# A change to a kernel

A Trainium2 kernel in raw Bass. Each change is traced through the code before it is run; then its result is given, and at the end why.

## The inputs

The reference program's inputs, by name, type and shape:

~~~text
x: float32 [8, 512, 512]
ctx_1024: float32 [8, 77, 512]
L0_ffn_w1: float32 [2048, 512]
L0_ffn_b1: float32 [2048]
L0_ffn_w2: float32 [512, 2048]
L0_ffn_b2: float32 [512]
~~~

## The kernel

This version passes the check below. Parts that the changes do not touch are left out, as marked.

~~~python
import concourse.bass as bass
from concourse import mybir
from concourse.alu_op_type import AluOpType as ALU
from contextlib import ExitStack
ACT = mybir.ActivationFunctionType
AX = mybir.AxisListType.X
F32 = mybir.dt.float32
BF16 = mybir.dt.bfloat16
P = 128
B, S, D = 8, 512, 512
T = 77
FF = 2048
Q = S // P
K = D // P
NF = FF // P
NT = B * Q
BIG = 1.0e30
EPS_LN = 1.0e-5
EPS_Q = 1.0e-8
MAGIC = 12582912.0
TWO23 = 8388608.0
C = P // B
CW = S // C + 1
SK = T + C - 1
RW = CW + 1
LAST = S - 1 - (C - 1) * CW
PAD = C * CW
DIAG = 40.0
OUT = 128.0
def constants(np):
    p = np.arange(P)
    c = RW - np.arange(RW, dtype=np.float32)
    step = np.eye(P) + np.where((p[:, None] // C == p[None, :] // C) & (p[:, None] == p[None, :] + 1), 1 / OUT, 0)
    first = np.where(p % C == 0, 0, BIG)
    begin = np.where(p % C == C - 1, RW - 1 - LAST, 0)
    return {
        "identity": np.eye(P, dtype=np.float32),
        "walk_step": step.astype(np.float32),
        "codes": np.broadcast_to(np.concatenate([c, c + DIAG]), (P, 2 * RW)).astype(np.float32).copy(),
        "ends": np.stack([first, begin], 1).astype(np.float32),
    }
WB = 8
RECIP_BITS = float(0x7EF311C3)
I32 = mybir.dt.int32
def build(nc, x, ctx_in, w1, b1, w2, b2, identity, walk_step, codes_in, ends_in, out):
    with ExitStack() as stack:
        def sb(name, shape, dt=F32):
            return stack.enter_context(nc.sbuf_tensor(name, shape, dt))
        def sem(name):
            return stack.enter_context(nc.semaphore(name))
# ... lines 51 to 54 left out
        ctx_rows = sb("ctx_rows", [P, B, D])
        ybuf = sb("ybuf", [P, 4, 512])
        ident = sb("ident", [P, P])
        identb = sb("identb", [P, P], BF16)
        walk = sb("walk", [P, P], BF16)
        codes = sb("codes", [P, 2 * RW])
        ends = sb("ends", [P, 2])
        stats = sb("stats", [P, 2, Q, 6])
        mv = sb("mv", [P, 2, Q, 2])
        small = sb("small", [P, 2, 7, Q])
        aa = sb("aa", [P, B])
        tiny = sb("tiny", [P, 1])
        magic = sb("magic", [P, 1])
        walked = sb("walked", [P, SK], BF16)
        wcodes = sb("wcodes", [P, 4, SK], BF16)
        span = sb("span", [P, 2, P])
        rmax = sb("rmax", [P, 2, Q])
        part = sb("part", [P, 8])
        ymax = sb("ymax", [P, NT + 4])
        wsc = sb("wsc", [P, 3, 20])
        bcol = sb("bcol", [P, NF + K])
        aff = sb("aff", [P, 6, NF])
        qrow = sb("qrow", [1, 8])
        qsc = sb("qsc", [P, 2, 2])
        onesr = sb("onesr", [1, P])
        hmax = sb("hmax", [P, B * 4 + 3])
        x2_dram = nc.dram_tensor("x2_dram", (B, P, Q, D), F32, kind="Internal").ap()
        h_dram = nc.dram_tensor("h_dram", (4, P, NF * S), F32, kind="Internal").ap()
        cost_dram = nc.dram_tensor("cost_dram", (B, C * (SK + 1) * CW), F32, kind="Internal").ap()
        s2_dram = nc.dram_tensor("s2_dram", (K, P), F32, kind="Internal").ap()
        b2_dram = nc.dram_tensor("b2_dram", (K, P), F32, kind="Internal").ap()
        half = 2 * NF * S
        X = big[:, 0:half].rearrange("p (b q d) -> p b q d", b=B, q=Q)
        Y2T = big[:, half:2 * half].rearrange("p (b k s) -> p b k s", b=B, k=K)
        H = big[:, :].rearrange("p (n f s) -> p n f s", n=4, f=NF)
        o = half
        R = big[:, o:o + (SK + 2) * RW]
        o += (SK + 2) * RW
        M = big[:, o:o + SK * RW]
        o += SK * RW
        COST = big[:, o:o + SK * CW]
        o += SK * CW
        L = big[:, o:o + SK * RW]
        o += SK * RW
        F = big[:, o:o + SK * RW]
        o += SK * RW
        assert o <= 2 * half
        ctxT = F[:, 0:K * B * T].rearrange("p (k n) -> p k n", k=K)
        dist = [z[:, 0:4 * PAD].rearrange("p (n s) -> p n s", n=4) for z in (R, M)]
        bbw = R[:, 4 * PAD:4 * PAD + 2 * Q * T].rearrange("p (n q i) -> p n q i", n=2, q=Q)
# ... lines 105 to 107 left out
        HI, MID, LO = [xq_store[0:T, 2048 * n:2048 * n + 2048].bitcast(BF16).rearrange("p (b d) -> p b d", b=B)
                       for n in range(3)]
        RAW = xq_store[:, :].rearrange("p (n s) -> p n s", n=NF)
        XQ = xq_store[:, :].bitcast(BF16).rearrange("p (b k s) -> p b k s", b=B, k=K)
        HQ = xq_store[:, :].bitcast(BF16).rearrange("p (n f s) -> p n f s", n=2, f=NF)
        Y = w1q_store[:, :].rearrange("p (n q d) -> p n q d", n=2, q=Q)
        YT = w2q_store[:, :].rearrange("p (n k s) -> p n k s", n=2, k=K)
        W1 = w1q_store[:, :].bitcast(BF16).rearrange("p (k f) -> p k f", k=K)
        W2 = w2q_store[:, :].bitcast(BF16).rearrange("p (f d) -> p f d", f=NF)
        XB = w1q_store[:, :].rearrange("p (n q d) -> p n q d", n=2, q=Q)
# ... lines 118 to 120 left out
        bank = [stack.enter_context(nc.psum_tensor(f"bank{n}", [P, 512], F32)) for n in range(8)]
# ... lines 122 to 126 left out
        s_aa = sem("s_aa")
        s_sq = sem("s_sq")
        s_e = sem("s_e")
# ... lines 130 to 137 left out
        s_tiny = sem("s_tiny")
        s_wmax = sem("s_wmax")
        s_ctp = sem("s_ctp")
        s_ctc = sem("s_ctc")
        s_var = sem("s_var")
        s_sd = sem("s_sd")
        s_y = sem("s_y")
        s_ytp = sem("s_ytp")
        s_ytc = sem("s_ytc")
        s_bb = sem("s_bb")
        s_d = sem("s_d")
        s_d2 = sem("s_d2")
        s_s0 = sem("s_s0")
        s_rc = sem("s_rc")
        s_c = sem("s_c")
        s_v = sem("s_v")
        s_wt = sem("s_wt")
        s_wq = sem("s_wq")
        s_wtp = sem("s_wtp")
        s_wtc = sem("s_wtc")
        s_dp = sem("s_dp")
        s_look = sem("s_look")
# ... lines 160 to 192 left out
        s_xbb = sem("s_xbb")
        s_l2 = sem("s_l2")
        s_o = sem("s_o")
        s_sum = sem("s_sum")
        s_out = [sem(f"s_out{n}") for n in range(2)]
        s_s2w = sem("s_s2w")
        s_s2r = sem("s_s2r")
        s_b1 = sem("s_b1")
        s_rows = sem("s_rows")
# ... lines 202 to 210 left out
        def _(sp):
            sp.dma_start(X[:, 0, :, :], x_v[0]).then_inc(s_x[0], 16)
            for dst, src in ((ident[:, :], identity), (ybuf[:, 0, 0:P], walk_step), (codes[:, :], codes_in),
                             (ends[:, :], ends_in)):
                sp.dma_start(dst, src).then_inc(s_const, 16)
            sp.dma_start(ctx_rows[0:T, :, :], ctx_in.rearrange("b i d -> i b d")).then_inc(s_ctx, 16)
            for b in range(1, 3):
                sp.dma_start(X[:, b, :, :], x_v[b]).then_inc(s_x[b], 16)
# ... lines 219 to 223 left out
            with nc.allow_non_contiguous_dma(reason="2048 words, off the critical path"):
                sp.dma_start(bcol[:, 0:NF], b1.rearrange("(n p) -> p n", p=P)).then_inc(s_b1, 16)
                sp.dma_start(bcol[:, NF:NF + K], b2.rearrange("(n p) -> p n", p=P)).then_inc(s_b1, 16)
            sp.wait_ge(s_zero, 1)
            for b in range(B):
                sp.dma_start(cost_dram[b, 0:C * SK * CW].rearrange("(c t) -> c t", c=C),
                             COST[C * b:C * b + C, :]).then_inc(s_gz, 16)
            sp.dma_start(cost_dram[:, C * SK * CW:].rearrange("b (o n) -> (b o) n", o=1),
                         COST[0:B, 0:C * CW]).then_inc(s_gz, 16)
            sp.wait_ge(s_gz, 16 * (B + 1))
            def read_costs(b):
                sp.wait_ge(s_gw[b % 2], 16 * (b // 2 + 1))
                sp.dma_start(COST[C * b:C * b + C, :],
                             cost_dram[b, 0:C * SK * CW].rearrange("(c t) -> c t", c=C)).then_inc(s_cost, 16)
            for b in range(B):
                sp.wait_ge(s_c, b + 1)
                skewed = cost_dram[b].rearrange("(c z) -> c z", c=C)[:, 0:T * CW]
                sp.dma_start(skewed.rearrange("c (i j) -> i c j", j=CW),
                             dist[b % 2][0:T, 3, :].rearrange("i (c j) -> i c j", j=CW)).then_inc(s_gw[b % 2], 16)
                if b >= 1:
                    read_costs(b - 1)
            read_costs(B - 1)
# ... lines 246 to 251 left out
            sp.wait_ge(s_lo, B)
            sp.dma_start(s2row, s2_dram.rearrange("n (o p) -> o (n p)", o=1).broadcast_to([P, D])).then_inc(s_s2r, 16)
            for n in range(4):
                for g in range(4):
# ... lines 256 to 258 left out
            for i in range(B):
# ... lines 260 to 262 left out
                if i >= 2:
                    sp.wait_ge(s_out[i % 2], 16 * (i // 2))
                sp.dma_start(XB[:, i % 2, :, :], x2_dram[order[i]]).then_inc(s_xb[i % 2], 16)
                if i == 0:
                    sp.wait_ge(s_rows, 1)
                    with nc.allow_non_contiguous_dma(reason="512 words"):
                        sp.dma_start(b2_dram.rearrange("n p -> p n"), aff[:, 1, 0:K]).then_inc(s_b2w, 16)
                    sp.wait_ge(s_b2w, 16)
                    sp.dma_start(b2row, b2_dram.rearrange("n (o p) -> o (n p)", o=1)
                                 .broadcast_to([P, D])).then_inc(s_b2r, 16)
                if i < 4:
                    for g in range(4):
# ... lines 275 to 277 left out
                        sp.dma_start(H[:, i, 4 * g:4 * g + 4, :],
                                     h_dram[i, :, g * 2048:g * 2048 + 2048]).then_inc(s_hre[i], 16)
                if i >= 1:
                    sp.wait_ge(s_sum, Q * i)
                    sp.dma_start(out_v[order[i - 1]], XB[:, (i - 1) % 2, :, :]).then_inc(s_out[(i - 1) % 2], 16)
            for q in range(Q):
                sp.wait_ge(s_sum, Q * (B - 1) + q + 1)
                sp.dma_start(out_v[order[B - 1]][:, q, :], XB[:, (B - 1) % 2, q, :]).then_inc(s_out[(B - 1) % 2], 16)
            sp.wait_ge(s_out[0], 16 * B // 2)
            sp.wait_ge(s_out[1], 16 * (B // 2 - 1 + Q))
        @block.gpsimd
        def _(pool):
            g = nc.gpsimd
            g.memset(COST, 0.0).then_inc(s_zero, 1)
            g.memset(tiny[:, :], 1e-30).then_inc(s_tiny, 1)
            g.memset(onesr[:, :], 1.0).then_inc(s_tiny, 1)
            g.memset(magic[:, :], MAGIC).then_inc(s_tiny, 1)
            for n in range(2):
                g.memset(dist[n][0:T, 3, S:PAD], BIG).then_inc(s_tiny, 1)
            pool.wait_ge(s_const, 64)
            g.tensor_copy(identb[:, :], ident[:, :]).then_inc(s_tiny, 1)
            g.tensor_copy(walk[:, :], ybuf[:, 0, 0:P]).then_inc(s_tiny, 1)
            pool.wait_ge(s_tiny, 7)
            for b in range(B):
                t = dist[b % 2][0:T]
                pool.wait_ge(s_sq, b + 1)
                g.tensor_tensor(t[:, 2, 0:S], t[:, 0, 0:S], t[:, 2, 0:S], ALU.subtract).then_inc(s_v, 1)
                pool.wait_ge(s_v, b + 1)
                pool.wait_ge(s_rc, b + 1)
                g.tensor_tensor(t[:, 2, 0:S], t[:, 2, 0:S], t[:, 3, 0:S], ALU.mult).then_inc(s_e, 1)
            for n in range(2 * NF):
                pool.wait_ge(s_wt, n + 1)
                if n >= 8:
                    pool.wait_ge(s_wtp, n - 7)
                g.tensor_scalar(wqb[:, n % 8, :], RAW[:, n % NF, :], -MAGIC, 1.0, ALU.add,
                                ALU.mult).then_inc(s_wq, 1)
                if n in (NF + 3, NF + 7):
                    for b in range(n - NF - 3, n - NF + 1):
                        pool.wait_ge(s_hi, b + 1)
                        g.tensor_tensor(ctx_rows[0:T, b, :], ctx_rows[0:T, b, :], HI[:, b, :],
                                        ALU.subtract).then_inc(s_r1, 1)
                if n in (NF + 11, NF + 15):
                    pool.wait_ge(s_wq, NF + 12)
                    for b in range(n - NF - 11, n - NF - 7):
                        pool.wait_ge(s_mid, b + 1)
                        g.tensor_tensor(LO[:, b, :], ctx_rows[0:T, b, :], MID[:, b, :], ALU.subtract).then_inc(s_lo, 1)
            for b in range(B):
                pool.wait_ge(s_ab, b + 1)
                if b >= 2:
                    pool.wait_ge(s_ex, Q * (b - 1))
                g.tensor_tensor(path[b % 2], spans[0], spans[1], ALU.mult).then_inc(s_path, 1)
            pool.wait_ge(s_qs, 1)
            for b in range(1, B, 2):
                pool.wait_ge(s_y2c, (b + 1) * K)
                for k in range(K):
                    ins = g.tensor_scalar(Y2T[:, b, k, :], Y2T[:, b, k, :], qsc[:, 0, 1:2], MAGIC, ALU.mult, ALU.add)
                ins.then_inc(s_xg, 1)
            pool.wait_ge(s_b2r, 16)
            for i in range(B):
                pool.wait_ge(s_xb[i % 2], 16 * (i // 2 + 1))
                for q in range(Q):
                    g.tensor_tensor(XB[:, i % 2, q, :], XB[:, i % 2, q, :], b2row, ALU.add).then_inc(s_xbb, 1)
                for q in range(Q):
                    n = i * Q + q
                    pool.wait_ge(s_xbb, n + 1)
                    pool.wait_ge(s_o, n + 1)
                    g.tensor_tensor(XB[:, i % 2, q, :], XB[:, i % 2, q, :], ybuf[:, q, :], ALU.add).then_inc(s_sum, 1)
        @block.scalar
        def _(act):
            a = nc.scalar
            ID = ACT.Identity
            for n in range(2 * K):
                act.wait_ge(s_ctp, n + 1)
                k, h = n // 2, n % 2
                a.activation(ctxT[:, k, 4 * T * h:4 * T * h + 4 * T], bank[n % 4][:, 0:4 * T], ID).then_inc(s_ctc, 1)
            def root(n, wait):
                act.wait_ge(s_var, wait)
                a.activation(small[:, n % 2, 1, :], small[:, n % 2, 0, :], ACT.Sqrt).then_inc(s_sd, 1)
            def costs(b):
                t = dist[b % 2][0:T]
                act.wait_ge(s_d, b + 1)
                if b >= 2:
                    act.wait_ge(s_c, b - 1)
                a.activation(t[:, 0, 0:S], bank[4 + b % 2][0:T, :], ACT.Relu, bias=aa[0:T, b:b + 1],
                             scale=-2.0).then_inc(s_d2, 1)
                act.wait_ge(s_d2, b + 1)
                a.activation(t[:, 1, 0:S], t[:, 0, 0:S], ACT.Sqrt, bias=tiny[0:T, :]).then_inc(s_s0, 1)
                act.wait_ge(s_s0, b + 1)
                a.activation(t[:, 2, 0:S], t[:, 1, 0:S], ACT.Square).then_inc(s_sq, 1)
            act.wait_ge(s_tiny, 7)
            root(0, 1)
            for b in range(B):
                if b >= 2:
                    act.wait_ge(s_aa, b - 1)
                a.activation(ybuf[0:T, 1 + b % 2, :], ctx_rows[0:T, b, :], ACT.Square,
                             accum_out=aa[0:T, b:b + 1]).then_inc(s_aa, 1)
            act.wait_ge(s_aa, B)
            root(1, 2)
            for b in range(B):
                if b >= 2:
                    act.wait_ge(s_d, b - 1)
                for k in range(K):
                    act.wait_ge(s_ytp, b * K + k + 1)
                    a.activation(YT[:, b % 2, k, :], bank[k][:, :], ID).then_inc(s_ytc, 1)
                if b >= 1:
                    costs(b - 1)
                if b + 2 < B:
                    root(b, b + 3)
            costs(B - 1)
            def weights(n):
                if n >= NF and n % 4 == 0:
                    act.wait_ge(s_wmax, 2 + (n - NF) // 4)
                col = n if n < NF else NF + (n - NF) // 4
                a.activation(RAW[:, n % NF, :], RAW[:, n % NF, :], ID, bias=magic[:, :],
                             scale=wsc[:, 2, col:col + 1]).then_inc(s_wt, 1)
            def turned(m):
                act.wait_ge(s_wtp, m + 1)
                src = bank[m % 4][:, 0:256].bitcast(BF16).rearrange("p (k f) -> p k f", k=4)
                if m < NF:
                    dst = W1[:, :, m * P:m * P + P]
                else:
                    dt_, h = (m - NF) // 4, (m - NF) % 4
                    dst = W2[:, 4 * h:4 * h + 4, dt_ * P:dt_ * P + P]
                a.activation(dst, src, ID).then_inc(s_wtc, 1)
            act.wait_ge(s_wmax, 1)
            for n in range(NF + 2):
# ... lines 404 to 407 left out
            for t in range(5):
# ... lines 409 to 411 left out
                if t == 0:
                    act.wait_ge(s_wq, NF + 4)
                    for b in range(B):
                        a.activation(HI[:, b, :], ctx_rows[0:T, b, :], ID).then_inc(s_hi, 1)
                else:
                    for n in range(NF + 4 * t - 4, NF + 4 * t):
                        turned(n)
                if t == 1:
                    act.wait_ge(s_wq, NF + 8)
                    for b in range(B):
                        act.wait_ge(s_r1, b + 1)
                        a.activation(MID[:, b, :], ctx_rows[0:T, b, :], ID).then_inc(s_mid, 1)
            with nc.allow_non_contiguous_dma(reason="512 words, off the critical path"):
                act.dma_start(s2_dram.rearrange("n p -> p n"), wsc[:, 1, NF:NF + 4]).then_inc(s_s2w, 16)
            def tokens_up(b):
                a.activation(Y2T[:, b, :, :], Y2T[:, b, :, :], ID, bias=magic[:, :],
                             scale=qsc[:, 0, 1:2]).then_inc(s_xt, 1)
# ... lines 429 to 462 left out
            for i in range(B):
                for g in range(4):
                    if i >= 4:
                        act.wait_ge(s_hre[i - 4], 64)
                    for f, m in [(f, 1) for f in range(4)] if i + g == 0 else [(4 * g, 4)]:
                        a.activation(H[:, i % 4, f:f + m, :], H[:, i % 4, f:f + m, :], ID,
                                     bias=magic[:, :], scale=qsc[:, 1, 1:2]).then_inc(s_ht, 1)
        @block.vector
        def _(dve):
            v = nc.vector
            chain = [0]
            def link(ins):
                chain[0] += 1
                ins.then_inc(s_dve, 1)
                dve.wait_ge(s_dve, chain[0])
            smalls = [0]
            def small_done(ins):
                smalls[0] += 1
                ins.then_inc(s_small, 1)
            def after_small():
                dve.wait_ge(s_small, smalls[0])
            def one_bn(b, q, src, base):
                v.bn_stats(stats[:, b % 2, q, :], src).then_inc(s_stat, 1)
            def rsqrt_step(b, n):
                m = small[:, b % 2]
                after_small()
                if n == 0:
                    small_done(v.reciprocal(m[:, 2, :], m[:, 1, :]))
                elif n == 1:
                    small_done(v.tensor_tensor(m[:, 3, :], m[:, 2, :], m[:, 2, :], ALU.mult))
                elif n == 2:
                    small_done(v.tensor_tensor(m[:, 3, :], m[:, 3, :], m[:, 0, :], ALU.mult))
                elif n == 3:
                    small_done(v.tensor_scalar(m[:, 3, :], m[:, 3, :], -0.5, 1.5, ALU.mult, ALU.add))
                else:
                    small_done(v.tensor_tensor(m[:, 5, :], m[:, 2, :], m[:, 3, :], ALU.mult))
            def variance(b, n):
                dve.wait_ge(s_stat, n)
                for q in range(Q):
                    v.bn_aggr(mv[:, b % 2, q, :], stats[:, b % 2, q, :]).then_inc(s_small, 1)
                smalls[0] += Q
                after_small()
                v.tensor_scalar(small[:, b % 2, 0, :], mv[:, b % 2, :, 1], EPS_LN, None, ALU.add).then_inc(s_var, 1)
            def w1_max(n):
                if n % 8 == 0:
                    dve.wait_ge(s_raw[n // 8], 16)
                v.tensor_reduce(wsc[:, 0, n:n + 1], RAW[:, n, :], AX, ALU.max,
                                apply_absolute_value=True).then_inc(s_dve, 1)
                chain[0] += 1
            for b in range(B + 4):
                p = b - 1
                if b < B:
                    dve.wait_ge(s_x[b], 16)
                for q in range(Q):
                    if b < B:
                        v.bn_stats(stats[:, b % 2, q, :], X[:, b, q, :]).then_inc(s_stat, 1)
                    if 0 <= p < B:
                        if q == 0:
                            dve.wait_ge(s_sd, p + 1)
                        rsqrt_step(p, q)
                if 0 <= p < B:
                    rsqrt_step(p, 4)
                    m = small[:, p % 2]
                    after_small()
                    small_done(v.tensor_tensor(m[:, 4, :], m[:, 5, :], m[:, 5, :], ALU.mult))
                if b < B:
                    variance(b, Q * (b + 1))
                if 0 <= p < B:
                    if p >= 2:
                        dve.wait_ge(s_ytp, K * (p - 1))
                    for q in range(Q):
                        v.tensor_scalar(Y[:, p % 2, q, :], X[:, p, q, :], mv[:, p % 2, q, 0:1], m[:, 5, q:q + 1],
                                        ALU.subtract, ALU.mult).then_inc(s_y, 1)
                    after_small()
                    small_done(v.tensor_tensor(m[:, 4, :], m[:, 4, :], mv[:, p % 2, :, 1], ALU.mult))
                if b - 3 >= 0 and b - 3 < B:
                    n = b - 3
                    t = dist[n % 2][0:T]
                    dve.wait_ge(s_s0, n + 1)
                    if n >= 2:
                        dve.wait_ge(s_gw[n % 2], 16 * (n // 2))
                    v.tensor_scalar(t[:, 3, 0:S].bitcast(I32), t[:, 1, 0:S].bitcast(I32), -1.0, RECIP_BITS, ALU.mult,
                                    ALU.add).then_inc(s_rc, 1)
                if 3 <= b < 11:
                    w1_max(2 * (b - 3))
                if 0 <= p < B:
                    after_small()
                    if p >= 2:
                        dve.wait_ge(s_d, p - 1)
                    v.tensor_scalar(bbw[:, p % 2, :, :], m[:, 4, :].unsqueeze(2).broadcast_to([P, Q, T]), -0.5 * D,
                                    None, ALU.mult).then_inc(s_bb, 1)
                if 3 <= b < 11:
                    w1_max(2 * (b - 3) + 1)
                if b - 3 >= 0 and b - 3 < B:
                    dve.wait_ge(s_e, n + 1)
                    v.scalar_tensor_tensor(out=t[:, 3, 0:S], in0=t[:, 1, 0:S], scalar=2.0, in1=t[:, 2, 0:S],
                                           op0=ALU.mult, op1=ALU.add).then_inc(s_c, 1)
            dve.wait_ge(s_dve, chain[0])
            link(v.tensor_scalar(wsc[:, 1, 0:NF], wsc[:, 0, 0:NF], EPS_Q, 1.0 / 127.0, ALU.max, ALU.mult))
            v.reciprocal(wsc[:, 2, 0:NF], wsc[:, 1, 0:NF]).then_inc(s_wmax, 1)
            def row(t, a, n):
                return R[:, t * RW + a:t * RW + a + n]
            left = [C * (i // C) + (i % C - 1) % C for i in range(32)]
# ... lines 566 to 574 left out
            chain[0] += 2
            v.tensor_tensor(M[:, 0:CW], row(0, 1, CW), row(0, 0, CW), ALU.min).then_inc(s_dp, 1)
            dve.wait_ge(s_cost, 16 * B)
            for t in range(SK):
                dve.wait_ge(s_dp, 1 + 3 * t)
                v.tensor_tensor_scan(row(t + 1, 1, CW), M[:, t * CW:t * CW + CW], COST[:, t * CW:t * CW + CW],
                                     row(t + 1, 0, 1), ALU.min, ALU.add).then_inc(s_dp, 1)
                v.tensor_tensor(F3[:, t, 1:RW], row(t, 0, CW), row(t, 1, CW), ALU.is_le).then_inc(s_dve, 1)
                dve.wait_ge(s_dp, 2 + 3 * t)
                if t + 1 < SK:
                    v.tensor_tensor(M[:, (t + 1) * CW:(t + 2) * CW], row(t + 1, 1, CW), row(t + 1, 0, CW),
                                    ALU.min).then_inc(s_dp, 1)
                    v.stream_shuffle(row(t + 2, 0, 1), row(t + 1, CW, 1), left).then_inc(s_dp, 1)
                v.tensor_tensor(L3[:, t, 1:RW], row(t + 1, 0, CW), M[:, t * CW:t * CW + CW],
                                ALU.is_lt).then_inc(s_dve, 1)
# ... lines 590 to 592 left out
            def way_on(k, n):
# ... lines 594 to 597 left out
                if n == 0:
                    v.scalar_tensor_tensor(out=F3[:, a:e, 1:RW], in0=F3[:, a:e, 1:RW], scalar=DIAG + 1,
                                           in1=codes[:, 1:RW].unsqueeze(1).broadcast_to([P, e - a, CW]),
                                           op0=ALU.mult, op1=ALU.add).then_inc(s_way, 1)
                elif n == 1:
                    dve.wait_ge(s_way, 3 * k + 1)
# ... lines 604 to 635 left out
            for n in range(SK):
# ... lines 637 to 642 left out
                v.scalar_tensor_tensor(out=junk, in0=both, scalar=at,
                                       in1=N3[:, t, :].unsqueeze(1).broadcast_to([P, 2, RW]), op0=ALU.is_equal,
                                       op1=ALU.mult, accum_out=walked[:, t:t + 1]).then_inc(s_look, 1)
                if n % WB < 3:
                    way_on(n // WB + 1, n % WB)
# ... lines 648 to 653 left out
            link(v.tensor_tensor(wcodes[:, 2, :], wcodes[:, 0, :], wcodes[:, 1, :], ALU.add))
            link(v.tensor_scalar(wcodes[:, 1, :], walked[:, :], DIAG + 0.5, -DIAG - 1, ALU.is_ge, ALU.mult))
            v.tensor_tensor(wcodes[:, 3, :], walked[:, :], wcodes[:, 1, :], ALU.add).then_inc(s_dsk, 1)
            dve.wait_ge(s_dskp, 1)
            link(v.tensor_copy(span[0:T, :, :], bank[7][0:T, 0:2 * P].rearrange("p (n c) -> p n c", n=2)))
            def on_path(b):
                c3 = codes[0:T, 1:RW].unsqueeze(1).broadcast_to([T, C, CW])
                sp3 = span[0:T, :, :].rearrange("p n (c b) -> p n b c", b=B)
                if b >= 1:
                    dve.wait_ge(s_path, b)
                for n, op in ((0, ALU.is_ge), (1, ALU.is_le)):
                    ins = v.tensor_tensor(spans[n].rearrange("p (c j) -> p c j", c=C), c3,
                                          sp3[:, n, b, :].unsqueeze(2).broadcast_to([T, C, CW]), op)
                ins.then_inc(s_ab, 1)
            on_path(0)
            on_path(1)
            for b in range(B + 1):
# ... lines 671 to 674 left out
                for q in range(Q):
                    n = b * Q + q
                    if b < B:
                        dve.wait_ge(s_ex, n + 1)
                        v.tensor_tensor_reduce(X[:, b, q, :], bank[4 + n % 4][:, :], X[:, b, q, :], 1.0, -3.0e38,
                                               ALU.add, ALU.max, rmax[:, b % 2, q:q + 1]).then_inc(s_x2, 1)
                    if p >= 0:
                        if q == 0:
                            dve.wait_ge(s_sd, B + p + 1)
                        rsqrt_step(p, q)
                for q in range(Q):
# ... lines 686 to 703 left out
            def step_size(n, src):
                v.tensor_reduce(ymax[:, NT + n:NT + n + 1], src, AX, ALU.max).then_inc(s_mx, 1)
                dve.wait_ge(s_mxp, n + 1)
                link(v.tensor_reduce(qrow[:, 0:1], bank[7][0:1, 0:P], AX, ALU.max))
                link(v.tensor_scalar(qrow[:, 1:2], qrow[:, 0:1], EPS_Q, 1.0 / 255.0, ALU.max, ALU.mult))
                v.reciprocal(qrow[:, 2:3], qrow[:, 1:2]).then_inc(s_qr, 1)
                dve.wait_ge(s_qb, n + 1)
                v.tensor_copy(qsc[:, n, :], bank[6][:, 0:2]).then_inc(s_qs, 1)
                dve.wait_ge(s_qs, n + 1)
            def on_grid(dst, bias, scale, t, done):
                link(v.reciprocal(t[0], scale))
                link(v.tensor_tensor(t[0], bias, t[0], ALU.mult))
                link(v.scalar_tensor_tensor(out=t[1], in0=t[0], scalar=-1.0, in1=t[0], op0=ALU.mult, op1=ALU.max))
                link(v.tensor_scalar(t[2], t[1], TWO23, TWO23, ALU.add, ALU.subtract))
                link(v.tensor_tensor(t[3], t[1], t[2], ALU.subtract))
                link(v.scalar_tensor_tensor(out=t[3], in0=t[1], scalar=TWO23, in1=t[3], op0=ALU.is_ge, op1=ALU.mult))
                link(v.tensor_tensor(t[2], t[2], t[3], ALU.add))
                link(v.tensor_scalar(t[0], t[0], 0.0, 2.0, ALU.is_ge, ALU.mult))
                link(v.scalar_tensor_tensor(out=t[2], in0=t[0], scalar=-1.0, in1=t[2], op0=ALU.add, op1=ALU.mult))
                v.tensor_tensor(dst, t[2], scale, ALU.mult).then_inc(done, 1)
            step_size(0, ymax[:, 0:NT])
            def tokens_down(b):
                dve.wait_ge(s_xg if b % 2 else s_xt, b // 2 + 1)
                v.tensor_scalar(XQ[:, b, :, :], Y2T[:, b, :, :], MAGIC, 0.0, ALU.subtract, ALU.max).then_inc(s_xq, 1)
            dve.wait_ge(s_wtp, 2 * NF)
            tokens_down(0)
# ... lines 730 to 739 left out
            for f in range(NF - 4, NF):
                dve.wait_ge(s_h, (B - 1) * NF + f + 1)
                n = B * 4 - 1 + f - (NF - 4)
                v.tensor_reduce(hmax[:, n:n + 1], H[:, (B - 1) % 4, f, :], AX, ALU.max).then_inc(s_hm, 1)
            dve.wait_ge(s_hm, B * 4 + 3)
            step_size(1, hmax[:, :])
            link(v.tensor_scalar(aff[:, 0, 0:K], wsc[:, 1, NF:NF + K], qsc[:, 1, 0:1], None, ALU.mult))
            on_grid(aff[:, 1, 0:K], bcol[:, NF:NF + K], aff[:, 0, 0:K], [aff[:, 2 + i, 0:K] for i in range(4)], s_rows)
            dve.wait_ge(s_s2r, 16)
            def hidden(i):
                for g in range(4):
                    if i >= 2 and g == 0:
                        dve.wait_ge(s_l2, Q * (i - 1))
                    for f, m in [(f, 1) for f in range(4)] if i + g == 0 else [(4 * g, 4)]:
                        dve.wait_ge(s_ht, f + 1 if m == 1 else 4 * i + g + 4)
                        v.tensor_scalar(HQ[:, i % 2, f:f + m, :], H[:, i % 4, f:f + m, :], MAGIC, 255.0,
                                        ALU.subtract, ALU.min).then_inc(s_hq, 1)
            hidden(0)
            link(v.tensor_scalar(s2row, s2row, qsc[:, 1, 0:1], None, ALU.mult))
            for i in range(B):
                if i + 1 < B:
                    hidden(i + 1)
                for q in range(Q):
                    n = i * Q + q
                    dve.wait_ge(s_l2, n + 1)
                    if n >= 4:
                        dve.wait_ge(s_sum, n - 3)
                    v.tensor_tensor(ybuf[:, q, :], bank[n % 4][:, :], s2row, ALU.mult).then_inc(s_o, 1)
        @block.tensor
        def _(pe):
            t = nc.tensor
            pe.wait_ge(s_ctx, 16)
            pe.wait_ge(s_const, 64)
            for n in range(2 * K):
                k, h = n // 2, n % 2
                if n >= 4:
                    pe.wait_ge(s_ctc, n - 3)
                for j in range(4):
                    last = t.transpose(bank[n % 4][:, T * j:T * j + T],
                                       ctx_rows[0:T, 4 * h + j, k * P:k * P + P], ident[0:T, 0:T])
                last.then_inc(s_ctp, 1)
            def turn(b):
                for k in range(K):
                    if b == 0 and k == 0:
                        pe.wait_ge(s_ctc, 2 * K)
                    if b >= 1:
                        pe.wait_ge(s_ytc, (b - 1) * K + k + 1)
                    for q in range(Q):
                        if k == 0:
                            pe.wait_ge(s_y, b * Q + q + 1)
                        last = t.transpose(bank[k][:, q * P:q * P + P], Y[:, b % 2, q, k * P:k * P + P], ident[:, :])
                    last.then_inc(s_ytp, 1)
            def distances(b):
                d = bank[4 + b % 2][0:T, :]
                pe.wait_ge(s_ytc, (b + 1) * K)
                if b >= 2:
                    pe.wait_ge(s_d2, b - 1)
                pe.wait_ge(s_bb, b + 1)
                for k in range(K):
                    t.matmul(d, ctxT[:, k, b * T:b * T + T], YT[:, b % 2, k, :], start=(k == 0), stop=False)
                for q in range(Q):
                    last = t.matmul(d[:, q * P:q * P + P], bbw[:, b % 2, q, :], ident[:, :], start=False,
                                    stop=(q == Q - 1))
                last.then_inc(s_d, 1)
            for b in range(B):
                turn(b)
                if b >= 1:
                    distances(b - 1)
            distances(B - 1)
            def turn_weights(n, k):
                if k == 0:
                    pe.wait_ge(s_wq, n + 1)
                    if n == 0:
                        pe.wait_ge(s_ytc, B * K)
                    if n >= 4:
                        pe.wait_ge(s_wtc, n - 3)
                ins = t.transpose(bank[n % 4][:, 64 * k:64 * k + 64].bitcast(BF16), wqb[:, n % 8, k * P:k * P + P],
                                  identb[:, :])
                if k == 3:
                    ins.then_inc(s_wtp, 1)
# ... lines 820 to 822 left out
            for n in range(SK - 1):
                c = SK - 1 - n
                pe.wait_ge(s_look, n + 1)
                t.matmul(bank[6][:, c - 1:c], walk[:, :], walked[:, c:c + 1], start=True, stop=True).then_inc(s_step, 1)
                if n >= 31:
                    turn_weights(NF + (n - 31) // 4, (n - 31) % 4)
# ... lines 829 to 831 left out
            for n in range(2):
                for c in range(C):
                    last = t.matmul(bank[7][0:T, n * P + c * B:n * P + c * B + B], wcodes[:, 2 + n, c:c + T],
                                    identb[:, c:c + C * (B - 1) + 1:C], start=True, stop=True)
            last.then_inc(s_dskp, 1)
            def gather(b):
                pe.wait_ge(s_path, b + 1)
                pe.wait_ge(s_lo, b + 1)
                for q in range(Q):
# ... lines 841 to 845 left out
                    for part_, first in ((HI, True), (MID, False), (LO, False)):
                        last = t.matmul(bank[4 + n % 4][:, :], path[b % 2][:, q * P:q * P + P], part_[:, b, :],
                                        start=first, stop=(part_ is LO))
                    last.then_inc(s_ex, 1)
            def turn2(b):
                for k in range(K):
                    if b == 0 and k == 0:
                        pe.wait_ge(s_wtc, 2 * NF)
                    if b >= 1:
                        pe.wait_ge(s_y2c, (b - 1) * K + k + 1)
                    for q in range(Q):
                        if k == 0:
                            pe.wait_ge(s_y2, b * Q + q + 1)
                        last = t.transpose(bank[k][:, q * P:q * P + P], ybuf[:, q, k * P:k * P + P], ident[:, :])
                    last.then_inc(s_y2p, 1)
            def spread(n):
                pe.wait_ge(s_mx, n + 1)
                t.transpose(bank[7][0:1, 0:P], ymax[:, NT + n:NT + n + 1], ident[:, :]).then_inc(s_mxp, 1)
                pe.wait_ge(s_qr, n + 1)
                t.matmul(bank[6][:, 0:2], onesr[:, :], qrow[:, 1:3], start=True, stop=True).then_inc(s_qb, 1)
# ... lines 866 to 907 left out
_INS = ["x", "ctx_1024", "L0_ffn_w1", "L0_ffn_b1", "L0_ffn_w2", "L0_ffn_b2"]
def kernel(**inputs):
# ... lines 910 to 918 left out
    for name, a in arrays.items():
        args.append(nc.dram_tensor(name, a.shape, mybir.dt.from_np(a.dtype), kind="ExternalInput").ap())
    out = nc.dram_tensor("out_0", (B, S, D), F32, kind="ExternalOutput").ap()
# ... lines 922 to 925 left out
~~~

## The check

Each version is built for the chip and then run in the instruction-level simulator with its race detector on. The run must end, and the outputs must be finite and agree with the reference within bounds. A version can fail by a data race, a semaphore race, a deadlock, NaN or inf, wrong values, a read of memory that it has not written, or a refusal by the build. The simulator fills memory that was never written with NaN and refuses most reads of bytes that still belong to an earlier tile.

## Change 1, to the kernel above

~~~diff
--- before.py
+++ after.py
@@ -40,7 +40,7 @@
         "ends": np.stack([first, begin], 1).astype(np.float32),
     }
 WB = 8
-RECIP_BITS = float(0x7EF311C3)
+RECIP_BITS = float(0x7E7311C3)
 I32 = mybir.dt.int32
 def build(nc, x, ctx_in, w1, b1, w2, b2, identity, walk_step, codes_in, ends_in, out):
     with ExitStack() as stack:
@@ -67,7 +67,8 @@
         magic = sb("magic", [P, 1])
         walked = sb("walked", [P, SK], BF16)
         wcodes = sb("wcodes", [P, 4, SK], BF16)
-        span = sb("span", [P, 2, P])
+        span = sb("span", [P, 2, P], BF16)
+        codesb = sb("codesb", [P, RW], BF16)
         rmax = sb("rmax", [P, 2, Q])
         part = sb("part", [P, 8])
         ymax = sb("ymax", [P, NT + 4])
@@ -297,14 +298,17 @@
             pool.wait_ge(s_const, 64)
             g.tensor_copy(identb[:, :], ident[:, :]).then_inc(s_tiny, 1)
             g.tensor_copy(walk[:, :], ybuf[:, 0, 0:P]).then_inc(s_tiny, 1)
-            pool.wait_ge(s_tiny, 7)
-            for b in range(B):
+            g.tensor_copy(codesb[:, :], codes[:, 0:RW]).then_inc(s_tiny, 1)
+            pool.wait_ge(s_tiny, 8)
+            for b in range(B - 1):
                 t = dist[b % 2][0:T]
                 pool.wait_ge(s_sq, b + 1)
                 g.tensor_tensor(t[:, 2, 0:S], t[:, 0, 0:S], t[:, 2, 0:S], ALU.subtract).then_inc(s_v, 1)
                 pool.wait_ge(s_v, b + 1)
                 pool.wait_ge(s_rc, b + 1)
                 g.tensor_tensor(t[:, 2, 0:S], t[:, 2, 0:S], t[:, 3, 0:S], ALU.mult).then_inc(s_e, 1)
+                pool.wait_ge(s_e, b + 1)
+                g.tensor_tensor(t[:, 3, 0:S], t[:, 1, 0:S], t[:, 2, 0:S], ALU.add).then_inc(s_c, 1)
             for n in range(2 * NF):
                 pool.wait_ge(s_wt, n + 1)
                 if n >= 8:
@@ -337,7 +341,7 @@
                 pool.wait_ge(s_xb[i % 2], 16 * (i // 2 + 1))
                 for q in range(Q):
                     g.tensor_tensor(XB[:, i % 2, q, :], XB[:, i % 2, q, :], b2row, ALU.add).then_inc(s_xbb, 1)
-                for q in range(Q):
+                for q in range(Q if i < B - 1 else Q - 1):
                     n = i * Q + q
                     pool.wait_ge(s_xbb, n + 1)
                     pool.wait_ge(s_o, n + 1)
@@ -346,15 +350,12 @@
         def _(act):
             a = nc.scalar
             ID = ACT.Identity
-            for n in range(2 * K):
-                act.wait_ge(s_ctp, n + 1)
-                k, h = n // 2, n % 2
-                a.activation(ctxT[:, k, 4 * T * h:4 * T * h + 4 * T], bank[n % 4][:, 0:4 * T], ID).then_inc(s_ctc, 1)
             def root(n, wait):
                 act.wait_ge(s_var, wait)
                 a.activation(small[:, n % 2, 1, :], small[:, n % 2, 0, :], ACT.Sqrt).then_inc(s_sd, 1)
             def costs(b):
                 t = dist[b % 2][0:T]
+                act.wait_ge(s_aa, b + 1)
                 act.wait_ge(s_d, b + 1)
                 if b >= 2:
                     act.wait_ge(s_c, b - 1)
@@ -364,14 +365,12 @@
                 a.activation(t[:, 1, 0:S], t[:, 0, 0:S], ACT.Sqrt, bias=tiny[0:T, :]).then_inc(s_s0, 1)
                 act.wait_ge(s_s0, b + 1)
                 a.activation(t[:, 2, 0:S], t[:, 1, 0:S], ACT.Square).then_inc(s_sq, 1)
-            act.wait_ge(s_tiny, 7)
             root(0, 1)
-            for b in range(B):
-                if b >= 2:
-                    act.wait_ge(s_aa, b - 1)
-                a.activation(ybuf[0:T, 1 + b % 2, :], ctx_rows[0:T, b, :], ACT.Square,
-                             accum_out=aa[0:T, b:b + 1]).then_inc(s_aa, 1)
-            act.wait_ge(s_aa, B)
+            for n in range(2 * K):
+                act.wait_ge(s_ctp, n + 1)
+                k, h = n // 2, n % 2
+                a.activation(ctxT[:, k, 4 * T * h:4 * T * h + 4 * T], bank[n % 4][:, 0:4 * T], ID).then_inc(s_ctc, 1)
+            act.wait_ge(s_tiny, 8)
             root(1, 2)
             for b in range(B):
                 if b >= 2:
@@ -379,6 +378,10 @@
                 for k in range(K):
                     act.wait_ge(s_ytp, b * K + k + 1)
                     a.activation(YT[:, b % 2, k, :], bank[k][:, :], ID).then_inc(s_ytc, 1)
+                if b >= 2:
+                    act.wait_ge(s_aa, b - 1)
+                a.activation(ybuf[0:T, 1 + b % 2, :], ctx_rows[0:T, b, :], ACT.Square,
+                             accum_out=aa[0:T, b:b + 1]).then_inc(s_aa, 1)
                 if b >= 1:
                     costs(b - 1)
                 if b + 2 < B:
@@ -509,6 +512,27 @@
                 v.tensor_reduce(wsc[:, 0, n:n + 1], RAW[:, n, :], AX, ALU.max,
                                 apply_absolute_value=True).then_inc(s_dve, 1)
                 chain[0] += 1
+            def normalized(p):
+                m = small[:, p % 2]
+                if p >= 2:
+                    dve.wait_ge(s_ytp, K * (p - 1))
+                for q in range(Q):
+                    v.tensor_scalar(Y[:, p % 2, q, :], X[:, p, q, :], mv[:, p % 2, q, 0:1], m[:, 5, q:q + 1],
+                                    ALU.subtract, ALU.mult).then_inc(s_y, 1)
+                after_small()
+                small_done(v.tensor_tensor(m[:, 4, :], m[:, 4, :], mv[:, p % 2, :, 1], ALU.mult))
+            def rsqrt_end(p):
+                m = small[:, p % 2]
+                rsqrt_step(p, 4)
+                after_small()
+                small_done(v.tensor_tensor(m[:, 4, :], m[:, 5, :], m[:, 5, :], ALU.mult))
+            def half_square(p):
+                m = small[:, p % 2]
+                after_small()
+                if p >= 2:
+                    dve.wait_ge(s_d, p - 1)
+                v.tensor_scalar(bbw[:, p % 2, :, :], m[:, 4, :].unsqueeze(2).broadcast_to([P, Q, T]), -0.5 * D,
+                                None, ALU.mult).then_inc(s_bb, 1)
             for b in range(B + 4):
                 p = b - 1
                 if b < B:
@@ -516,25 +540,23 @@
                 for q in range(Q):
                     if b < B:
                         v.bn_stats(stats[:, b % 2, q, :], X[:, b, q, :]).then_inc(s_stat, 1)
-                    if 0 <= p < B:
+                    if 1 <= p < B:
                         if q == 0:
                             dve.wait_ge(s_sd, p + 1)
                         rsqrt_step(p, q)
-                if 0 <= p < B:
-                    rsqrt_step(p, 4)
-                    m = small[:, p % 2]
-                    after_small()
-                    small_done(v.tensor_tensor(m[:, 4, :], m[:, 5, :], m[:, 5, :], ALU.mult))
+                if 1 <= p < B:
+                    rsqrt_end(p)
                 if b < B:
                     variance(b, Q * (b + 1))
-                if 0 <= p < B:
-                    if p >= 2:
-                        dve.wait_ge(s_ytp, K * (p - 1))
+                if b == 0:
+                    dve.wait_ge(s_sd, 1)
                     for q in range(Q):
-                        v.tensor_scalar(Y[:, p % 2, q, :], X[:, p, q, :], mv[:, p % 2, q, 0:1], m[:, 5, q:q + 1],
-                                        ALU.subtract, ALU.mult).then_inc(s_y, 1)
-                    after_small()
-                    small_done(v.tensor_tensor(m[:, 4, :], m[:, 4, :], mv[:, p % 2, :, 1], ALU.mult))
+                        rsqrt_step(0, q)
+                    rsqrt_end(0)
+                    normalized(0)
+                    half_square(0)
+                if 1 <= p < B:
+                    normalized(p)
                 if b - 3 >= 0 and b - 3 < B:
                     n = b - 3
                     t = dist[n % 2][0:T]
@@ -545,18 +567,16 @@
                                     ALU.add).then_inc(s_rc, 1)
                 if 3 <= b < 11:
                     w1_max(2 * (b - 3))
-                if 0 <= p < B:
-                    after_small()
-                    if p >= 2:
-                        dve.wait_ge(s_d, p - 1)
-                    v.tensor_scalar(bbw[:, p % 2, :, :], m[:, 4, :].unsqueeze(2).broadcast_to([P, Q, T]), -0.5 * D,
-                                    None, ALU.mult).then_inc(s_bb, 1)
+                if 1 <= p < B:
+                    half_square(p)
                 if 3 <= b < 11:
                     w1_max(2 * (b - 3) + 1)
-                if b - 3 >= 0 and b - 3 < B:
-                    dve.wait_ge(s_e, n + 1)
-                    v.scalar_tensor_tensor(out=t[:, 3, 0:S], in0=t[:, 1, 0:S], scalar=2.0, in1=t[:, 2, 0:S],
-                                           op0=ALU.mult, op1=ALU.add).then_inc(s_c, 1)
+                if b - 3 == B - 1:
+                    dve.wait_ge(s_sq, B)
+                    dve.wait_ge(s_rc, B)
+                    link(v.tensor_tensor(t[:, 2, 0:S], t[:, 0, 0:S], t[:, 2, 0:S], ALU.subtract))
+                    link(v.tensor_tensor(t[:, 2, 0:S], t[:, 2, 0:S], t[:, 3, 0:S], ALU.mult))
+                    v.tensor_tensor(t[:, 3, 0:S], t[:, 1, 0:S], t[:, 2, 0:S], ALU.add).then_inc(s_c, 1)
             dve.wait_ge(s_dve, chain[0])
             link(v.tensor_scalar(wsc[:, 1, 0:NF], wsc[:, 0, 0:NF], EPS_Q, 1.0 / 127.0, ALU.max, ALU.mult))
             v.reciprocal(wsc[:, 2, 0:NF], wsc[:, 1, 0:NF]).then_inc(s_wmax, 1)
@@ -657,7 +677,7 @@
             dve.wait_ge(s_dskp, 1)
             link(v.tensor_copy(span[0:T, :, :], bank[7][0:T, 0:2 * P].rearrange("p (n c) -> p n c", n=2)))
             def on_path(b):
-                c3 = codes[0:T, 1:RW].unsqueeze(1).broadcast_to([T, C, CW])
+                c3 = codesb[0:T, 1:RW].unsqueeze(1).broadcast_to([T, C, CW])
                 sp3 = span[0:T, :, :].rearrange("p n (c b) -> p n b c", b=B)
                 if b >= 1:
                     dve.wait_ge(s_path, b)
@@ -743,9 +763,6 @@
                 v.tensor_reduce(hmax[:, n:n + 1], H[:, (B - 1) % 4, f, :], AX, ALU.max).then_inc(s_hm, 1)
             dve.wait_ge(s_hm, B * 4 + 3)
             step_size(1, hmax[:, :])
-            link(v.tensor_scalar(aff[:, 0, 0:K], wsc[:, 1, NF:NF + K], qsc[:, 1, 0:1], None, ALU.mult))
-            on_grid(aff[:, 1, 0:K], bcol[:, NF:NF + K], aff[:, 0, 0:K], [aff[:, 2 + i, 0:K] for i in range(4)], s_rows)
-            dve.wait_ge(s_s2r, 16)
             def hidden(i):
                 for g in range(4):
                     if i >= 2 and g == 0:
@@ -754,7 +771,12 @@
                         dve.wait_ge(s_ht, f + 1 if m == 1 else 4 * i + g + 4)
                         v.tensor_scalar(HQ[:, i % 2, f:f + m, :], H[:, i % 4, f:f + m, :], MAGIC, 255.0,
                                         ALU.subtract, ALU.min).then_inc(s_hq, 1)
+                    if i + g == 0:
+                        link(v.tensor_scalar(aff[:, 0, 0:K], wsc[:, 1, NF:NF + K], qsc[:, 1, 0:1], None, ALU.mult))
+                        on_grid(aff[:, 1, 0:K], bcol[:, NF:NF + K], aff[:, 0, 0:K],
+                                [aff[:, 2 + i, 0:K] for i in range(4)], s_rows)
             hidden(0)
+            dve.wait_ge(s_s2r, 16)
             link(v.tensor_scalar(s2row, s2row, qsc[:, 1, 0:1], None, ALU.mult))
             for i in range(B):
                 if i + 1 < B:
@@ -765,6 +787,11 @@
                     if n >= 4:
                         dve.wait_ge(s_sum, n - 3)
                     v.tensor_tensor(ybuf[:, q, :], bank[n % 4][:, :], s2row, ALU.mult).then_inc(s_o, 1)
+            dve.wait_ge(s_o, NT)
+            dve.wait_ge(s_xbb, NT)
+            dve.wait_ge(s_sum, NT - 1)
+            v.tensor_tensor(XB[:, (B - 1) % 2, Q - 1, :], XB[:, (B - 1) % 2, Q - 1, :], ybuf[:, Q - 1, :],
+                            ALU.add).then_inc(s_sum, 1)
         @block.tensor
         def _(pe):
             t = nc.tensor
@@ -791,21 +818,20 @@
                     last.then_inc(s_ytp, 1)
             def distances(b):
                 d = bank[4 + b % 2][0:T, :]
-                pe.wait_ge(s_ytc, (b + 1) * K)
                 if b >= 2:
                     pe.wait_ge(s_d2, b - 1)
-                pe.wait_ge(s_bb, b + 1)
                 for k in range(K):
-                    t.matmul(d, ctxT[:, k, b * T:b * T + T], YT[:, b % 2, k, :], start=(k == 0), stop=False)
-                for q in range(Q):
-                    last = t.matmul(d[:, q * P:q * P + P], bbw[:, b % 2, q, :], ident[:, :], start=False,
-                                    stop=(q == Q - 1))
+                    if k == K - 1:
+                        pe.wait_ge(s_bb, b + 1)
+                        for q in range(Q):
+                            t.matmul(d[:, q * P:q * P + P], bbw[:, b % 2, q, :], ident[:, :], start=False, stop=False)
+                    pe.wait_ge(s_ytc, b * K + k + 1)
+                    last = t.matmul(d, ctxT[:, k, b * T:b * T + T], YT[:, b % 2, k, :], start=(k == 0),
+                                    stop=(k == K - 1))
                 last.then_inc(s_d, 1)
             for b in range(B):
                 turn(b)
-                if b >= 1:
-                    distances(b - 1)
-            distances(B - 1)
+                distances(b)
             def turn_weights(n, k):
                 if k == 0:
                     pe.wait_ge(s_wq, n + 1)
~~~

### Trace

**Step 1. Hunks in order.**
- RECIP_BITS drops by 0x00800000.
- `span` becomes BF16, and `codesb` [P, 34] BF16 is new.
- Pool: a `codesb` copy, `s_tiny` to 8, cost loop over 7 batches, Pool now writes `t[:, 3]` and increments `s_c`.
- Pool tail: the last batch adds only q = 0..2 into XB (`s_sum`).
- ScalarE: `root(0, 1)` comes first, then the ctxT copies; the `aa` squares move into the batch loop, and `costs` waits on `s_aa`.
- VectorE: helpers `normalized`, `rsqrt_end`, `half_square`; batch 0 is finished in trip 0.
- VectorE: the eighth cost is computed there, touching `dist[1]`, `s_dve`, `s_c`.
- `on_path` reads `codesb`.
- `aff`/`s_rows` work moves inside `hidden(0)`, and the `s_s2r` wait moves after it.
- VectorE adds the last XB block.
- PE: `distances(b)` directly follows `turn(b)`, with the bbw matmuls before the last k, in banks 4 and 5.

**Step 2. Do the halved constant and the new sum agree?** Lowering a float's bits by 0x00800000 halves it, so t3 is about 0.5/s. The old result was 2s + e/s; the new one is s + e·0.5/s, exactly half. The path search only compares sums of costs, and BIG still dominates. The values keep their order.

**Step 3. Are BF16 `span` and `codesb` exact and written?** C = 16, CW = 33, RW = 34. Codes are integers 1..34, and with DIAG at most about 75, all exact in BF16. The `wcodes` values feeding bank 7 are already BF16. `codesb` is written by Pool under that name, then `pool.wait_ge(s_tiny, 8)`. Count: tiny, onesr, magic, two pads, identb, walk, codesb = 8. VectorE reads it long after `dve.wait_ge(s_sq, B)`, and ScalarE passed `act.wait_ge(s_tiny, 8)` before that. Space: span gives back 512 bytes and codesb takes 68. Closed.

**Step 4. ScalarE order.** `root(0, 1)` needs `s_var` 1, which VectorE gives in trip 0 before `dve.wait_ge(s_sd, 1)`. No cycle. The squares read `ctx_rows` after the `s_ctp` waits, and PE had waited for `s_ctx`. `ybuf` slot 1 + b % 2 is reused at b = 2 after `s_aa` 1. `costs(7)` waits `s_aa` 8, which loop trip 7 issued. Closed.

**Step 5. VectorE batch 0 and same-engine reads.** `rsqrt_step` calls `after_small()` first. m[:, 5] is complete through the `after_small()` in `rsqrt_end` before `normalized` reads it. m[:, 4] is covered by the calls in `normalized` and `half_square`. Trip 1 has p = 0 and skips, so nothing runs twice.

**Step 6. Can PE's new order lock?** `distances(0)` needs `s_bb` 1, now given in trip 0. `distances(2)` needs `s_d2` 1, from `costs(0)` in ScalarE trip 1, which needs only `turn(1)`. In the middle, `distances(5)` needs `s_bb` 6 from VectorE trip 6, which first needs `s_s0` 4 from `costs(3)` in ScalarE trip 4. `costs(3)` needs `s_d` 4 and `s_c` 2, both from earlier work. `distances(7)` needs `s_d2` 6 from trip 6. No cycle.

**Step 7. Bank contents.** k = 0 has start=True over 512 columns of bank 4 or 5. The bbw matmuls then add on set bits, and k = 3 adds last. The Trainium skill's PSUM page says a matmul without the first flag accumulates where the bit is set. `s_d` sits on the last matmul; PE matmuls complete in program order per the TensorE page, so bbw reads are covered too. Closed.

**Step 8. Buffer reuse around Pool's `t[:, 3]` write.** Pool waits `s_e` b + 1 before overwriting t3. VectorE's reciprocal for n = 2 waits `s_gw[0]` 16, so the DMA of batch 0 is finished. ScalarE's `costs(b)` waits `s_c` b - 1. These hold provided `s_c` counts batches in order.

**Step 9. Does `s_c` count batches in order?** It now has two incrementers: Pool for b = 0..6 and VectorE for b = 7. SP's `sp.wait_ge(s_c, b + 1)` at b = 6 wants 7, meaning Pool's batch 6 result in `dist[0]`.
The waits before VectorE's increment are `s_s0` 8, `s_gw[1]` 48, `s_sq` 8 and `s_rc` 8, plus `link` on its own `s_dve`.
`s_gw[1]` 48 comes from the third odd batch, b = 5, issued after `s_c` 6. It says nothing of Pool's seventh increment.
`s_sq` 8 comes from `costs(7)`, which waits `s_c` 6, `s_d` 8 and `s_aa` 8. `s_d` 8 needs `s_d2` 6 and `s_bb` 8. None involves Pool's batch 6.
The removed `dve.wait_ge(s_e, n + 1)` was the wait tying VectorE to Pool in each trip.

**Step 10. The schedule.** With `s_c` at 6, Pool may still be in its three batch-6 operations while VectorE finishes batch 7 on `dist[1]`. VectorE's increment makes 7, SP's wait for batch 6 passes, and the DMA reads `dist[0][0:T, 3]` while Pool has yet to write it. Either increment can meet the wait for 7. The timing is close, since ScalarE and VectorE together need about six shorter operations after `s_sq` 7 against Pool's three slower ones. No printed line orders them.

**Step 11. `s_sum`, the other shared counter.** The tail has `dve.wait_ge(s_sum, NT - 1)` ahead of its increment, with `s_xbb` 32 and `s_o` 32. Pool's 31 increments precede it, so this one closes. `s_c` has no counterpart.

**Step 12. `hidden(0)` move.** `aff` is computed after `s_qs` 2 and the four first pieces; `link` keeps the chain counted. SP's `s_rows` wait is met without needing anything later from VectorE. s2row is read only after `s_s2r` 16. Closed.

**Step 13. Weighing.** Values, banks, space and progress hold on the printed lines. What remains is `s_c`: Pool's seventh increment and VectorE's are unordered, and SP's wait for 7 can be met by either. The data race on `dist[0]` is its consequence. The forecast is a semaphore race on `s_c`.

Verdict before the run: it fails with a semaphore race (chance of passing: 17 in 100).

### Result

The version failed with a semaphore race.

~~~text
SemaphoreRace: DVE (I-1703) increments semaphore 140:s_c from 7 to 8 and is not ordered after SP (I-103)'s wait for it >= 7, which can be met by Pool (I-306) (incremented it to 7) and also by this update: on hardware the wait may pass after either.
~~~

## Trying a fix

Step 9 found this fault. The DVE increment (I-1703, `s_c` 7 to 8) is the batch 7 add; SP's wait (I-103) is the batch 6 one for 7; Pool (I-306) made the counted increment. Step 11 names the missing piece: a wait by VectorE on `s_c` for `B - 1`, like `s_sum`'s.

~~~diff
--- before.py
+++ after.py
@@ -577,4 +577,5 @@
                     link(v.tensor_tensor(t[:, 2, 0:S], t[:, 0, 0:S], t[:, 2, 0:S], ALU.subtract))
                     link(v.tensor_tensor(t[:, 2, 0:S], t[:, 2, 0:S], t[:, 3, 0:S], ALU.mult))
+                    dve.wait_ge(s_c, B - 1)
                     v.tensor_tensor(t[:, 3, 0:S], t[:, 1, 0:S], t[:, 2, 0:S], ALU.add).then_inc(s_c, 1)
             dve.wait_ge(s_dve, chain[0])
~~~

VectorE's increment now follows all seven Pool increments that SP's wait counts, so 7 can only mean Pool's batch 6 is written. The same wait keeps VectorE's later writes to `R`, which is `dist[0]`, behind Pool's reads. Pool's batch 6 needs only `s_sq` 7 and `s_rc` 7, both given earlier, so no cycle appears. The remaining risk is a second fault in left-out lines or in the moved work, which seems small. Chance of passing: 88 in 100.

The patched version passed the check.

The pass confirms the cure. The patch gives up only VectorE's freedom to finish the last batch ahead of Pool's batch 6; the version was not run on a chip. The forecast's "needs only `s_sq` 7 and `s_rc` 7" is false: that batch also waits for `s_v` 7 and `s_e` 7, from Pool itself, so there is still no cycle. The `s_sum` tail needed no mending.

## Why change 1 failed

For a wait for at least a count, an increment that it did not count is safe when ordered after the wait, or after the increments that it counted; the race message tests this.

Before the change VectorE alone raised `s_c`, in batch order.

A chip could be harmed: the Trainium skill's architecture page says engines run in parallel and synchronise only through semaphores, so the DMA could read batch 6's row before Pool's final add.

The trace in hindsight. The trace's forecast was right; steps 9 and 10 decided it.

Step 6, "which needs only `turn(1)`": `costs(0)` also waits for `s_d` 1 and `s_aa` 1. Both come earlier, so there is still no cycle.

Step 10, "about six shorter operations": `costs(7)` has three, and VectorE trip 10 has the reciprocal guess, `w1_max(14)`, `w1_max(15)` and three tensor operations, nine in all. The missing order stands.

Step 11, "so this one closes", holds. Nothing orders VectorE's increment after SP's wait for 31, but `dve.wait_ge(s_sum, NT - 1)` orders it after the 31 increments which that wait counts. The patched version kept these lines and passed.

To carry over. When a change hands one iteration's increment of a counting semaphore to a second engine, check every lower-threshold wait on it: the new increment must be ordered after that wait or after the increments that the wait counts, or the count may no longer tell whose work is done.
